# A change to a kernel

A Trainium2 kernel in raw Bass for eight cores. Each change is traced through the code before it is run; then its result is given, and at the end why.

## The inputs

From the reference program:

~~~python
kernel_name = 'mk_vit_tower_cls_d2_tok_img256_r4_586269'
~~~

The reference program's inputs, by name, type and shape, before any split over the cores:

~~~text
x: float32 [128, 64, 64, 3]
cls_tok: float32 [1, 1, 64]
L0_tok_fc0_w: float32 [3, 32]
L0_tok_fc0_b: float32 [32]
L0_tok_ln0_g: float32 [32]
L0_tok_ln0_b: float32 [32]
L0_tok_w1r: float32 [4, 32, 32, 12, 12]
L0_tok_w1i: float32 [4, 32, 32, 12, 12]
L0_tok_w2r: float32 [4, 32, 32, 12, 12]
L0_tok_w2i: float32 [4, 32, 32, 12, 12]
L0_tok_conv_w: float32 [4, 32, 32]
L0_tok_conv_b: float32 [4, 32]
L0_tok_ln_g: float32 [4, 32]
L0_tok_ln_b: float32 [4, 32]
L0_tok_fc1_w: float32 [32, 128]
L0_tok_fc1_b: float32 [128]
L0_tok_fc2_w: float32 [128, 64]
L0_tok_fc2_b: float32 [64]
L0_tok_fc3_w: float32 [64, 1]
L0_tok_fc3_b: float32 [1]
L0_attn_w_qkv: float32 [192, 64]
L0_attn_w_proj: float32 [64, 64]
L0_attn_b_proj: float32 [64]
L0_attn_rel_bias: float32 [127]
L0_ffn_gamma: float32 [64]
L0_ffn_beta: float32 [64]
L0_ffn_Wr: float32 [64, 8]
L0_ffn_br: float32 [8]
L0_ffn_W1: float32 [8, 64, 128]
L0_ffn_b1: float32 [8, 128]
L0_ffn_W2: float32 [8, 128, 64]
L0_ffn_b2: float32 [8, 64]
L1_attn_t: float32 [4]
L1_attn_w_qkv: float32 [64, 384]
L1_attn_mem_kv: float32 [2, 4, 32, 4]
L1_attn_w_out: float32 [128, 64]
L1_attn_b_out: float32 [64]
L1_attn_g_out: float32 [64]
L1_attn_g_pre: float32 [64]
L1_ffn_W1: float32 [64, 256]
L1_ffn_b1: float32 [256]
L1_ffn_Wg: float32 [256, 8]
L1_ffn_bg: float32 [8]
L1_ffn_Wd: float32 [8, 256, 64]
L1_ffn_bd: float32 [8, 64]
~~~

## The kernel

This version passes the check below. Parts that the changes do not touch are left out, as marked.

~~~python
from contextlib import ExitStack
import numpy as np
import concourse.bass as bass
from concourse import mybir
ALU = mybir.AluOpType
ACT = mybir.ActivationFunctionType
AX = mybir.AxisListType
F32 = mybir.dt.float32
BF16 = mybir.dt.bfloat16
F16 = mybir.dt.float16
SIDE = 64
CH = 32
LAYERS = 4
# ... lines 14 to 20 left out
NCH = QCOLS // CHUNK
HALF_NCH = NCH // 2
VAR_ROWS = HALF_NCH * WQ
# ... lines 24 to 69 left out
    half = np.repeat([1.0, -1.0], 64)
# ... lines 71 to 75 left out
def token_tower(nc, io, nq, bank, sem, sb, dram, tok):
    SLOTS = (LAYERS + 1) * nq
# ... lines 78 to 120 left out
    VARS = 64
    var_eps = sb("var_eps", [128, VARS], F32)
    rstd = [sb(f"rstd{n}", [128, VARS], F32) for n in range(2)]
    newton = sb("newton", [128, VARS], F32)
    SCALES = 3
    scale = [sb(f"scale{n}", [128, CHUNK], F32) for n in range(SCALES)]
    last_w, spare_w = mix_w[(LAYERS - 1) % 2], mix_w[LAYERS % 2]
    rows16 = rows[:].bitcast(F16)
    H1, H2, FC3_PAIRS = 8, 8, 4
    hidden1_full = [rows[:, b * CHUNK:(b + 1) * CHUNK] for b in range(H1)]
    hidden2_full = [last_w[:, b * CHUNK:(b + 1) * CHUNK] for b in range(H2)]
    logits = last_w[:, H2 * CHUNK:(H2 + 1) * CHUNK]
    tok_rows = last_w[:, (H2 + 1) * CHUNK:(H2 + 1) * CHUNK + 2 * SIDE]
    STACKS, UNIT = 3, 2 * CHUNK
    WEIGHT_PIECES = 4
    EARLY_UNITS = 2
    UNITS = QCOLS // UNIT
    stacked = [place[:].bitcast(F16)[0:STACK, n * WQ * UNIT:(n + 1) * WQ * UNIT]
               for place, n in ((spare_w, 0), (spare_w, 1), (variants, 0))]
    fc0_w = half_inv[1][0:XROWS, 0:2 * NCH * 128]
    raw = {}
    for place, group in ((dev, (("fc0_w", XROWS, NCH * 128),)),
                         (spec_y[:].bitcast(F32), (("conv_w", 128, LAYERS * 128), ("fc1_w", STACK, 128)))):
        at = 0
        for name, p, cols in group:
            raw[name] = place[0:p, at:at + cols]
            at += cols
    PASSES = ((0, 0), (1, 0), (0, 1))
    def product(out, left, right, start=True, stop=True):
        for n, (a, b) in enumerate(PASSES):
            mm = nc.tensor.matmul(out, left(a), right(b), start=start and n == 0, stop=stop and n == 2)
        return mm
    turn_ps, inv_ps, conv_ps = (bank[0], bank[1]), (bank[2], bank[3]), (bank[4], bank[5])
    logit_ps, bias_ps = bank[5], bank[7]
    var_ps = [bank[6][:, 0:VARS], bank[7][:, 0:VARS]]
    names = ("first_in norm_in late_in early_step fc0_ready late_step fold_w centered vary_done vary_act vary_dve spec_stored "
             "mixed_loaded tok_stored x_loaded x_high x_split "
             "inv_half_ps inv_half_high inv_half conv_done dev_ready square_ready var_added "
             "var_read rstd_step rstd_ready rstd_stored cls_stored normed gelu_done "
             "h_high h_ready rows_in fy_done fy_high fy_taken "
             "fw_done fw_act fw_dve mix_done mix_act mix_low bias_ps "
             "fc1_done fc1_act fc2_done fc2_act fc3_done logit_taken tok_turned tok_ready")
    s = {n: sem(n) for n in names.split()}
    stacked_in = [sem(f"stacked_in{n}") for n in range(STACKS)]
    scale_in = [sem(f"scale_in{n}") for n in range(SCALES)]
    weights_in = [[sem(f"weights{n}_in{piece}") for piece in range(WEIGHT_PIECES)] for n in range(2)]
    stack_loads = 16 * 3 * WQ
    spec_v = spec[:].rearrange("p (m n) -> p m n", n=QI)
    vary_v = variants[:].rearrange("p (m r s n) -> p r s m n", r=2, s=2, n=QI)
    stage_v = stage[:].bitcast(F16).rearrange("p (f g k n e) -> p e f k g n", f=KY // 4, k=KX, n=QI, e=2)
    stage_out = stage[:].rearrange("p (f r c) -> p r f c", f=KY // 4, r=2)
    loads = {"first_in": [(sign[:], "sign"), (raw["fc0_w"], "fc0_w"), (center[:], "center"), (bias_in[:], "bias_in")],
             "norm_in": [(mean_sel[:], "mean_sel"), (ident[:], "ident"),
                         (gain[:], "gain"), (shift[:], "shift")],
             "late_in": [(fwd_y[:], "fwd_y"), (fwd_w[:], "fwd_w"), (to_real[:], "to_real"),
                         (to_imag[:], "to_imag"), (inv_w[:], "inv_w"), (inv_y[:], "inv_y")]
             + [(raw[n], n) for n in ("conv_w", "fc1_w")] + [(fc2_w[:], "fc2_w"), (fc3_sel[:], "fc3_sel")]
             + [(fc1_b[:], "fc1_b"), (fc2_b[:], "fc2_b"), (fc3_b[:], "fc3_b")]}
    n_loads = {group: 16 * len(v) for group, v in loads.items()}
    def half_view(g, part, f):
        return half_inv[g % 2][:].rearrange("p (h x e j) -> p h e x j", h=2, x=WQ * 4, e=8)[:, part, 2 * f:2 * f + 2]
    def spec_y_view(part, f):
        return spec_y[:].rearrange("p (h e c k) -> p h c e k", h=2, k=KX, c=CH)[:, part, 8 * f:8 * f + 8]
    def mix_out(f):
        return inv_ps[f % 2][:, f // 2 * KX * NV * QI:(f // 2 + 1) * KX * NV * QI]
    def has_inverse(g):
        return nq <= g < SLOTS
    def has_forward(g):
        return 0 <= g < FORWARD
    def inverses(g, t, late):
        return (INVERSE_AT if g <= FORWARD else LAST_INVERSE_AT).get((t, late), ()) if has_inverse(g + 2) else ()
    def has_last_modes(g):
        return g == FORWARD - 1
    def conv_bank(g, t):
        return conv_ps[t % 2 if g <= FORWARD + 1 else 0]
    def dev_chunk(g, t):
        n = (NCH * g + t) % DEVS
        return dev[:, n * CHUNK:(n + 1) * CHUNK]
    TURN_AT = {4: 0, 5: 1, 6: 2, 7: 3}
    MIX_AT = {(0, 0): ((1, 0),), (0, 1): ((1, 1),), (1, 0): ((2, 0),), (1, 1): ((2, 1),)}
    FIRST_MIX_AT = NCH - 1
    FORWARD_Y_AT = {(1, 1): 0, (2, 0): 1, (2, 1): 2, (3, 0): 3}
    FORWARD_W_AT = 4
    VARY_AT = {5: 0, 6: 1}
    INVERSE_AT = {(5, 1): (0,), (6, 0): (1,), (6, 1): (2,), (7, 0): (3,)}
# ... lines 206 to 212 stand in the diff
    WEIGHTS_AT = {1: 0, 2: 1}
    STACK_AT = {2: (0, 3), 4: (1, 0), 5: (1, 1), 7: (1, 2)}
    PAIRS = NCH * WQ // 2
    CONV_STEPS, LATE_STEPS = 5, 7
    FC2_LAG, FC3_LAG = 3, 5
    HEAD_SLOTS = PAIRS + FC3_LAG
    FC3_GROUPS = PAIRS // FC3_PAIRS
    def pairs_at(t):
        return range(HEAD_SLOTS * t // NCH, HEAD_SLOTS * (t + 1) // NCH)
    FC2_BEFORE = pairs_at(6)[0] - FC2_LAG
    FOLDS = 6
    MIX_FILLS = KY // 4
    MIX_ORDER = (0, 2, 1)
    def sp_program(sp):
        def load_x(g):
            if g >= 1:
                sp.wait_ge(s["x_split"], g)
            sp.dma_start(x_in, io["x"][g]).then_inc(s["x_loaded"], 16)
        def load_weights(layer, piece):
            n = MODES * CH // WEIGHT_PIECES
            sp.dma_start(mix_w[layer % 2][:, piece * n:(piece + 1) * n], io["mix_w"][layer][:, piece * n:(piece + 1) * n]
                         ).then_inc(weights_in[layer % 2][piece], 16)
        def store_rstd(g, half):
            sp.wait_ge(s["rstd_ready"], 2 * g + half + 1)
            if g > 0:
                sp.wait_ge(s["normed"], NCH * (g - 1) + HALF_NCH * (half + 1))
            for k in range(COPIES):
                sp.dma_start(rstd_dram[half][:, k].rearrange("r (u e) -> u r e", e=VARS), rstd[half][:]
                             ).then_inc(s["rstd_stored"], 16)
        def load_scale(n):
            g, t = divmod(n, NCH)
            half, c = divmod(t, HALF_NCH)
            sp.wait_ge(s["rstd_stored"], 16 * COPIES * (2 * g + half + 1))
            if n >= SCALES:
                sp.wait_ge(s["normed"], n + 1 - SCALES)
            sp.dma_start(scale[n % SCALES][:], rstd_dram[half, c * WQ:(c + 1) * WQ].rearrange(
                "q k x -> (q k) x").unsqueeze(1).to_broadcast([WQ * COPIES, CH // COPIES, CHUNK])).then_inc(scale_in[n % SCALES], 16)
        def store_modes(g):
            sp.wait_ge(s["mix_low"], len(MIX_BANKS) * (g + 1))
            dst = spec_dram[g % nq].rearrange("(r f j) (o c) -> r f (j o) c", r=2, j=4, o=CH)
            for r in range(2):
                sp.dma_start(dst[r].rearrange("f p c -> p f c"), stage_out[:, r]).then_inc(s["spec_stored"], 16)
        def load_mixed(g):
            sp.wait_ge(s["spec_stored"], 32 * (g - nq + 1))
            if g > nq:
                sp.wait_ge(s["inv_half_ps"], D_FILLS * (g - nq))
            sp.dma_start(mixed[:], spec_dram[g % nq].rearrange("r (a c) -> (r a) c", a=4)
                         ).then_inc(s["mixed_loaded"], 16)
        def turn(g, f):
            sp.wait_ge(s["h_ready"], NCH * g + 2 * f + 2)
            if g > 0:
                sp.wait_ge(s["fy_done"], A_FILLS * g)
            for e in range(2):
                at = e * QCOLS + f * TURN
                sp.dma_start(rows16[:, at:at + TURN].rearrange("p (b r) -> p b r", r=128),
                             hidden[g % nq][:, at:at + TURN], transpose=True).then_inc(s["rows_in"], 16)
        def store_tokens(i):
            sp.wait_ge(s["tok_ready"], i + 1)
            for e in range(2):
                sp.dma_start(tok[i, e], tok_rows[64 * e:64 * e + 64, :].rearrange(
                    "p (a w) -> p a w", a=2)).then_inc(s["tok_stored"], 16)
        def stack(i, k):
            n = UNITS * i + k
            sp.wait_ge(s["h_ready"], NCH * FORWARD + 2 * (n + 1))
            if n == 0:
                sp.wait_ge(s["mix_done"], MIX_FILLS * (FORWARD - nq))
            if n == EARLY_UNITS:
                sp.wait_ge(s["mix_done"], MIX_FILLS * FORWARD)
            if n >= STACKS:
                sp.wait_ge(s["fc1_done"], 2 * WQ * (n - STACKS + 1))
            for part, e in enumerate((0, 1, 0)):
                for q in range(WQ):
                    sp.dma_start(stacked[n % STACKS][part * CH:(part + 1) * CH, q * UNIT:(q + 1) * UNIT],
                                 hidden[i][q * CH:(q + 1) * CH, e * QCOLS + k * UNIT:e * QCOLS + (k + 1) * UNIT]
                                 ).then_inc(stacked_in[n % STACKS], 16)
        load_x(0)
        for group in ("first_in", "norm_in"):
            for t, name in loads[group]:
                sp.dma_start(t, io[name]).then_inc(s[group], 16)
        load_x(1)
# ... lines 293 to 296 left out
        for g in range(-1, SLOTS):
# ... lines 298 to 301 left out
            for t in range(NCH):
                if 0 <= NCH * g + t + AHEAD < NCH * SLOTS:
                    load_scale(NCH * g + t + AHEAD)
                if t in STORE_AT:
                    of, half = (g, 1) if STORE_AT[t] == 0 else (g + 1, 0)
                    if 0 <= of < SLOTS:
                        store_rstd(of, half)
# ... lines 309 to 328 left out
    def pe_program(pe):
# ... lines 330 to 347 left out
        def add_var(g, t):
# ... lines 349 to 351 left out
            half, n = divmod(t, HALF_NCH)
            if n == 0 and g > 0:
                pe.wait_ge(s["var_read"], 2 * g + half - 1)
            for x in range(2):
                row = x * VAR_ROWS + n * WQ
                for j in range(4):
                    c = (t % SQ) * CHUNK + j * 2 * VARS + x * VARS
                    mm = nc.tensor.matmul(var_ps[half][CH * j:CH * (j + 1), :],
                                          mean_sel[:, CH - WQ - row:2 * CH - WQ - row], squares[:, c:c + VARS],
                                          start=(n == 0 and x == 0), stop=(n == HALF_NCH - 1 and x == 1))
# ... lines 362 to 393 left out
        def forward_y(g, f):
# ... lines 395 to 400 left out
            elif g > 0:
# ... lines 402 to 445 left out
        def head(i, pairs):
# ... lines 447 to 462 left out
            def fc2(v):
# ... lines 464 to 466 left out
                if i == 0 and v == FC2_BEFORE:
                    pe.wait_ge(s["inv_half"], D_FILLS * (SLOTS - nq))
# ... lines 469 to 518 left out
        for g in range(-1, SLOTS):
            following = g + 1 < SLOTS
# ... lines 521 to 541 left out
    def act_program(act):
# ... lines 543 to 573 left out
            act.activation(spec_y_view(0, f), turn_ps[f % 2][:, 0:8 * 2 * SK].rearrange(
                "p (c e k) -> p c e k", c=8, k=KX), ACT.Copy).then_inc(s["fy_high"], 1)
        def take_variants(g, h):
            ps = turn_ps[0][:, 0:HALF * QI].rearrange("p (m n) -> p m n", n=QI)
            act.wait_ge(s["vary_done"], 4 * g + 2 * h + 1)
            act.activation(vary_v[:, 0, 0, h * HALF:(h + 1) * HALF], ps, ACT.Copy)
            act.activation(vary_v[:, 1, 1, h * HALF:(h + 1) * HALF], ps, ACT.Copy, scale=sign[:, 0:1]
                           ).then_inc(s["vary_act"], 1)
        def take_spectra(g, f):
            sv = spec[:].rearrange("p (q k m e) -> p k m q e", q=KY, k=KX, m=2)
            ks = B_SETS[f]
            act.wait_ge(s["fw_done"], B_FILLS * g + f + 1)
            pv = inv_ps[f][:, 0:len(ks) * 2 * RK].rearrange(
                "p (k m r q) -> p k m r q", m=2, r=2, q=KY)
            for r in range(2):
                cp = act.activation(sv[64 * r:64 * r + 64, ks[0]:ks[-1] + 1, :, :, 0],
                                    pv[0:64, :, :, r, :], ACT.Copy)
            cp.then_inc(s["fw_act"], 1)
        def take_mix(g, b):
            fs = MIX_BANKS[b]
            act.wait_ge(s["mix_done"], MIX_FILLS * g + (2, 3)[b])
            if b == 0 and g > 0:
                act.wait_ge(s["spec_stored"], 32 * g)
            for f in fs:
                op = act.activation(stage_v[:, 0, f], mix_out(f).rearrange("p (k g n) -> p k g n", k=KX, n=QI), ACT.Copy)
            op.then_inc(s["mix_act"], 1)
        def head(i, pairs):
            def gelu1(u):
                act.wait_ge(s["fc1_done"], 2 * PAIRS * i + u + 1)
                if 2 * PAIRS * i + u >= H1:
                    act.wait_ge(s["fc2_done"], (2 * PAIRS * i + u - H1) // 2 + 1)
                act.activation(hidden1_full[u % H1], turn_ps[u % 2][:], ACT.Gelu, bias=fc1_b[:],
                               scale=1 / W_SCALE).then_inc(s["fc1_act"], 1)
            def gelu2(v):
                act.wait_ge(s["fc2_done"], PAIRS * i + v + 1)
                if PAIRS * i + v >= H2:
                    act.wait_ge(s["fc3_done"], (PAIRS * i + v - H2) // FC3_PAIRS + 1)
                act.activation(hidden2_full[v % H2], inv_ps[v % 2][:], ACT.Gelu, bias=fc2_b[:]).then_inc(s["fc2_act"], 1)
            for v in pairs:
                if FC2_LAG <= v < PAIRS + FC2_LAG:
                    gelu2(v - FC2_LAG)
                if v < PAIRS:
                    gelu1(2 * v)
                    gelu1(2 * v + 1)
        for g in range(-1, SLOTS):
            following = g + 1 < SLOTS
            for t in range(NCH):
                if g >= 0:
                    gelu_high(g, t)
                if following:
                    square(g + 1, t)
                if has_forward(g - 2) and not has_last_modes(g - 2) and t == 2:
                    take_mix(g - 2, 0)
                if has_forward(g - 1) and t == 2:
                    spec_y_high(g - 1, 0)
                if has_forward(g - 2) and not has_last_modes(g - 2) and t == 2:
                    take_mix(g - 2, 1)
                if has_forward(g - 1):
                    if t == 2:
                        spec_y_high(g - 1, 1)
                    if t == 3:
                        spec_y_high(g - 1, 2)
                        spec_y_high(g - 1, 3)
                    if t == FORWARD_W_AT:
                        take_spectra(g - 1, 0)
                        take_spectra(g - 1, 1)
                    if t in VARY_AT:
                        take_variants(g - 1, VARY_AT[t])
                for late in range(2):
                    for f in inverses(g, t, late):
                        half_high(g + 2, f)
                if g > FORWARD:
                    head(g - FORWARD - 1, pairs_at(t))
            if has_forward(g - 1) and has_last_modes(g - 1):
                for b in range(len(MIX_BANKS)):
                    take_mix(g - 1, b)
        head(nq - 1, range(HEAD_SLOTS))
    def dve_program(dve):
        def root_op(g, half, k):
            n = 2 * g + half
# ... lines 654 to 659 stand in the diff
                dve.wait_ge(s["var_read"], n + 1)
                if g > 0:
# ... lines 662 to 684 stand in the diff
                "p (e x j) -> p e x j", e=2, x=WQ * 4), half_view(g, 0, f), ALU.subtract
                              ).then_inc(s["inv_half"], 1)
        def deviation(g, t):
            P = g // nq
            dve.wait_ge(s["conv_done"], 8 * g + t + 1)
            if NCH * g + t >= DEVS:
                dve.wait_ge(s["h_ready"], NCH * g + t + 1 - DEVS)
            dve.tensor_scalar(dev_chunk(g, t), conv_bank(g, t)[:],
                              1 / W_SCALE, bias[:, P:P + 1], ALU.mult, ALU.add
                              ).then_inc(s["dev_ready"], 1)
        def normalize(g, t):
            n = NCH * g + t
            dve.wait_ge(scale_in[n % SCALES], 16 * (n // SCALES + 1))
            d = dev_chunk(g, t)
            dve.tensor_tensor(d, d, scale[n % SCALES][:], ALU.mult).then_inc(s["normed"], 1)
        def spec_y_low(g, f):
            dve.wait_ge(s["fy_high"], A_FILLS * g + f + 1)
            dve.tensor_tensor(spec_y_view(1, f), turn_ps[f % 2][:, 0:8 * 2 * SK].rearrange(
                "p (c e k) -> p c e k", c=8, k=KX), spec_y_view(0, f), ALU.subtract
                              ).then_inc(s["fy_taken"], 1)
        def take_spectra(g, f):
            sv = spec[:].rearrange("p (q k m e) -> p k m q e", q=KY, k=KX, m=2)
            ks = B_SETS[f]
            dve.wait_ge(s["fw_done"], B_FILLS * g + f + 1)
            pv = inv_ps[f][:, 0:len(ks) * 2 * RK].rearrange(
                "p (k m r q) -> p k m r q", m=2, r=2, q=KY)
            for r in range(2):
                cp = dve.tensor_copy(sv[64 * r:64 * r + 64, ks[0]:ks[-1] + 1, :, :, 1],
                                     pv[64:128, :, :, r, :])
            cp.then_inc(s["fw_dve"], 1)
        def mix_low(g, b):
            fs = MIX_BANKS[b]
            dve.wait_ge(s["mix_act"], len(MIX_BANKS) * g + b + 1)
            for f in fs:
                op = dve.tensor_tensor(stage_v[:, 1, f], mix_out(f).rearrange("p (k g n) -> p k g n", k=KX, n=QI),
                                       stage_v[:, 0, f], ALU.subtract)
            op.then_inc(s["mix_low"], 1)
        def take_variants(g, h):
            ps = turn_ps[1][:, 0:HALF * QI].rearrange("p (m n) -> p m n", n=QI)
            dve.wait_ge(s["vary_done"], 4 * g + 2 * h + 2)
            dve.tensor_copy(vary_v[:, 1, 0, h * HALF:(h + 1) * HALF], ps)
            dve.tensor_scalar(vary_v[:, 0, 1, h * HALF:(h + 1) * HALF], ps, sign[:, 1:2], None, ALU.mult
                              ).then_inc(s["vary_dve"], 1)
        def take_logits(i):
            dve.wait_ge(s["fc3_done"], FC3_GROUPS * (i + 1))
            if i > 0:
                dve.wait_ge(s["tok_turned"], i)
            dve.tensor_scalar(logits, logit_ps[:], fc3_b[:], None, ALU.add).then_inc(s["logit_taken"], 1)
        def take_tokens(i):
            dve.wait_ge(s["tok_turned"], i + 1)
            if i > 0:
                dve.wait_ge(s["tok_stored"], 32 * i)
            for j in range(2):
                for odd in range(2):
                    cp = dve.tensor_copy(
                        tok_rows.rearrange("p (a t o j h e) -> p o j a h t e", a=2, o=2, j=2, h=2, e=2)[:, odd, j],
                        logit_ps[:].rearrange("p (a j o h x) -> p o j a h x", a=2, j=2, o=2, h=2)[
                            :, odd, j, :, :, 0:NCH].rearrange("p a h (t e) -> p a h t e", e=2))
            cp.then_inc(s["tok_ready"], 1)
        def fold_step(name, sem, count, k):
            wv = raw[name].rearrange("p (b o) -> p b o", o=CH)
            p, blocks = wv.shape[0], wv.shape[1]
            sums = col_sum[0:p, 0:blocks]
            if k > 0:
                dve.wait_ge(s[sem], count + k)
            if k == 0:
                op = dve.tensor_reduce(sums, wv, AX.X, ALU.add)
            elif k == 1:
                op = dve.tensor_scalar(sums, sums, 1.0 / CH, None, ALU.mult)
            else:
                op = dve.tensor_tensor(wv, wv, sums.unsqueeze(2).to_broadcast([p, blocks, CH]), ALU.subtract)
            op.then_inc(s[sem], 1)
        def high_weights(w, name):
            return dve.tensor_scalar(w[:, 0:w.shape[1] // 2], raw[name], W_SCALE, None, ALU.mult)
        def low_weights(w, name):
            half = w.shape[1] // 2
            return dve.scalar_tensor_tensor(out=w[:, half:], in0=raw[name], scalar=W_SCALE, in1=w[:, 0:half],
                                            op0=ALU.mult, op1=ALU.subtract)
        def late_weights(t):
            if t == 0:
                dve.wait_ge(s["late_in"], n_loads["late_in"])
            if t < 3:
                fold_step("conv_w", "late_step", 0, t)
            elif t == 3:
                dve.wait_ge(s["late_step"], 3)
                high_weights(conv_w[:], "conv_w").then_inc(s["late_step"], 1)
            elif t == 4:
                dve.wait_ge(s["late_step"], 4)
                low_weights(conv_w[:], "conv_w").then_inc(s["late_step"], 1)
            elif t == 5:
                dve.tensor_scalar(fc1_w[:], raw["fc1_w"], W_SCALE, None, ALU.mult).then_inc(s["late_step"], 1)
                dve.wait_ge(s["late_step"], CONV_STEPS + 1)
                low = slice(2 * CH, STACK)
                dve.scalar_tensor_tensor(out=fc1_w[low, :], in0=raw["fc1_w"][low, :], scalar=W_SCALE,
                                         in1=fc1_w[low, :], op0=ALU.mult, op1=ALU.subtract
                                         ).then_inc(s["late_step"], 1)
        dve.wait_ge(s["first_in"], n_loads["first_in"])
        for k in range(3):
            fold_step("fc0_w", "early_step", 0, k)
        dve.wait_ge(s["early_step"], 3)
        high_weights(fc0_w, "fc0_w").then_inc(s["early_step"], 1)
        dve.wait_ge(s["early_step"], 4)
        low_weights(fc0_w, "fc0_w").then_inc(s["fc0_ready"], 1)
        dve.wait_ge(s["bias_ps"], 1)
        dve.tensor_copy(bias[:], bias_ps[:, 0:LAYERS + 1]).then_inc(s["early_step"], 1)
        dve.wait_ge(s["early_step"], 5)
        def root_ops(g, t, steps):
            of, half = (g, 1) if t < HALF_NCH else (g + 1, 0)
            if 0 <= of < SLOTS:
                for k in steps:
                    root_op(of, half, k)
        for g in range(-1, SLOTS):
            following = g + 1 < SLOTS
            for t in range(NCH):
                if t == FORWARD_W_AT and has_forward(g - 1):
# ... lines 800 to 811 stand in the diff
                    spec_y_low(g - 1, 0)
                if has_forward(g - 2) and not has_last_modes(g - 2) and t == 2:
                    mix_low(g - 2, 1)
                if has_forward(g - 1):
                    if t == 2:
                        spec_y_low(g - 1, 1)
                    if t == 3:
                        spec_y_low(g - 1, 2)
# ... lines 820 to 827 stand in the diff
                for late in range(2):
                    for f in inverses(g, t, late):
                        half_low(g + 2, f)
                if g == 0:
                    late_weights(t)
                if g > FORWARD:
                    if t == 0 and g > FORWARD + 1:
                        take_logits(g - FORWARD - 2)
                    if t == 1 and g > FORWARD + 1:
                        take_tokens(g - FORWARD - 2)
            if has_forward(g - 1) and has_last_modes(g - 1):
                for b in range(len(MIX_BANKS)):
                    mix_low(g - 1, b)
        take_logits(nq - 2)
        take_tokens(nq - 2)
# ... lines 843 to 848 stand in the diff
            wv = mix_w[layer % 2][:, piece * n * CH:(piece + 1) * n * CH].rearrange("p (m o) -> p m o", o=CH)
            fold = w_fold[:].rearrange("p (m o) -> p m o", o=CH // 2)
            if part == 0:
                pool.wait_ge(weights_in[layer % 2][piece], 16 * (layer // 2 + 1))
                if 4 * layer + piece > 0:
                    pool.wait_ge(s["centered"], 4 * layer + piece)
                pool.tensor_tensor(fold, wv[:, :, 0:16], wv[:, :, 16:32], ALU.add).then_inc(s["fold_w"], 1)
            elif part < 5:
                w = 16 >> part
                pool.wait_ge(s["fold_w"], b + part)
                pool.tensor_tensor(fold[:, :, 0:w], fold[:, :, 0:w], fold[:, :, w:2 * w], ALU.add
                                   ).then_inc(s["fold_w"], 1)
            elif part == 5:
                pool.wait_ge(s["fold_w"], b + 5)
                pool.tensor_tensor(fold[:, :, 0:1], fold[:, :, 0:1],
                                   sign[:, 2:3].unsqueeze(2).to_broadcast([128, n, 1]), ALU.mult
                                   ).then_inc(s["fold_w"], 1)
            elif part == 6:
                pool.wait_ge(s["fold_w"], b + 6)
                pool.tensor_tensor(wv, wv, fold[:, :, 0:1].to_broadcast([128, n, CH]), ALU.subtract
                                   ).then_inc(s["centered"], 1)
        def low_h(g, t):
            pool.wait_ge(s["h_high"], 8 * g + t + 1)
            state = hidden[g % nq]
            pool.tensor_tensor(state[:, QCOLS + t * CHUNK:QCOLS + (t + 1) * CHUNK],
                               dev_chunk(g, t),
                               state[:, t * CHUNK:(t + 1) * CHUNK], ALU.subtract
                               ).then_inc(s["h_ready"], 1)
        def split_x(g):
            pool.wait_ge(s["x_loaded"], 16 * (g + 1))
            if g >= 2:
                pool.wait_ge(s["conv_done"], 8 * (g - 1))
            pair = x16[g % 2]
            pool.tensor_tensor(pair[:, 0:CHUNK], x_in, sign[0:XROWS, 3:4].to_broadcast([XROWS, CHUNK]),
                               ALU.mult).then_inc(s["x_high"], 1)
            pool.wait_ge(s["x_high"], g + 1)
            pool.tensor_tensor(pair[:, CHUNK:2 * CHUNK], x_in, pair[:, 0:CHUNK], ALU.subtract
                               ).then_inc(s["x_split"], 1)
        pool.wait_ge(s["first_in"], n_loads["first_in"])
        split_x(0)
        split_x(1)
        for g in range(-1, SLOTS):
            layer, quad = divmod(g + 1, nq)
# ... lines 892 to 897 stand in the diff
                    center_weights(layer, 2 * quad + piece, part + 1)
            if g + 3 < nq:
                split_x(g + 3)
    return s, sp_program, pe_program, act_program, dve_program, pool_program
D = 64
SEQ = SIDE + 1
HEADS, HD = 8, 8
WIN = 64
EXPERTS = 8
HID = 128
LHEADS, LHD, MEM = 4, 32, 4
KEYS = SEQ + MEM
CORES = 8
IMAGES = 128
PER_CORE = IMAGES // CORES
ROWS = 104
def tail_constants(rows):
    c = {}
    c["head_rows"] = np.kron(np.eye(HEADS), np.ones((HD, 1)))
    c["pair_mask"] = np.kron(np.eye(2), np.ones((WIN, HD))).reshape(2 * WIN, 1, 2 * HD) * np.ones((1, 4, 1))
    c["context_mask"] = np.kron(np.eye(LHEADS), np.ones((LHD, LHD))) * LHD ** -0.5
    c["mem_ident"] = np.broadcast_to(np.eye(MEM)[:, None, :], (MEM, PER_CORE, MEM))
    c["expert_no"] = np.broadcast_to(np.arange(EXPERTS), (rows, EXPERTS))
    return {k: np.ascontiguousarray(np.asarray(v, np.float32).reshape(v.shape[0], -1)) for k, v in c.items()}
def token_transformer(nc, io, bank, sem, sb, tower_done, tokens, out):
    NIMG = tokens.shape[0] // SEQ
    NTOK = NIMG * SEQ
    NT = NTOK // ROWS
    XC = NT * D
    assert NT * ROWS == NTOK
    h = sb("tok_h", [ROWS, XC], F32)
    x = sb("tok_x", [ROWS, XC], F32)
    area = [sb(f"area{n}", [128, NTOK + (NIMG * MEM if n == 0 else 0)], F32) for n in range(4)]
    y, y_last = area[3][0:ROWS, 0:XC], area[0][0:ROWS, 0:XC]
    stat = sb("stat", [ROWS, 6 * NT], F32)
    seed = sb("tok_seed", [ROWS, NT], mybir.dt.int32)
    small = sb("small", [128, 6 * NT * EXPERTS], F32)
    keys_ex = sb("keys_ex", [128, 4 * 512], F32)
    work = sb("work", [128, 2 * 512], F32)
    wide = sb("wide", [128, 2 * 512], F32)
    values_sb = sb("values", [128, 4 * D], F32)
    narrow = sb("narrow", [128, 4 * 128], F32)
    q_sums = sb("q_sums", [128, 4 * LHEADS], F32)
    sums = sb("sums", [128, 2 * 32], F32)
    shapes = {k: io[k].shape for k in (
        "head_rows pair_mask context_mask mem_ident expert_no ident a_wq a_wk a_wv a_wproj a_bproj a_rel "
        "a_rel1 b_gamma b_beta b_wr b_br b_w1 b_b1 b_w2 b_b2 c_wq c_wk c_wv c_wout c_bout c_gout c_gpre "
        "d_w1 d_b1 d_wg d_bg d_wd d_bd").split()}
    groups = {"all": "ident expert_no", "a": "head_rows pair_mask a_wq a_wk a_wv a_wproj a_bproj a_rel a_rel1",
              "b": "b_gamma b_beta b_wr b_br b_w1 b_b1 b_w2 b_b2",
              "c": "context_mask c_wq c_wk c_wv c_wout c_bout c_gout c_gpre",
              "d": "d_w1 d_b1 d_wg d_bg d_wd d_bd"}
    groups = {g: v.split() for g, v in groups.items()}
    W = {}
    size = {g: sum(int(np.prod(shapes[k][1:])) for k in v) for g, v in groups.items()}
    w_all = sb("w_all", [128, size["all"]], F32)
    for g, v in groups.items():
        at = 0
        tile = w_all if g == "all" else sb("w_" + g, [128, size[g]], F32)
        for k in v:
            n = int(np.prod(shapes[k][1:]))
            W[k] = tile[0:shapes[k][0], at:at + n]
            at += n
    LOW_ROW, BIAS_ROWS = 32, 64
    ones_row = sb("ones_row", [BIAS_ROWS, ROWS], F16)
    bias16 = {k: sb("bias16_" + k, [BIAS_ROWS, EXPERTS * D], F16) for k in ("b_b2", "d_bd")}
    SPLITS = "b_w1 b_w2 b_b2 d_w1 d_wd d_bd".split()
    w16 = {}
    STACKED = {k: sb("stacked_" + k, [2 * D, W[k].shape[1]], F16) for k in ("b_w1", "d_w1")}
    for k in SPLITS:
        if k in bias16:
            continue
        n = W[k].shape[1]
        pair = sb("w16_" + k, [shapes[k][0], 2 * n], F16)
        w16[k] = [pair[:, e * n:(e + 1) * n] for e in range(2)]
    RING = 4
    hid32 = [sb(f"hid32_{n}", [HID, 512], F32) for n in range(RING)]
    hid16 = [sb(f"hid16_{n}", [HID, 2 * 512], F16) for n in range(RING)]
    x16 = sb("tok_x16", [2 * D, NTOK], F16)
    gate16 = [sb(f"gate16_{n}", [HID, 2 * NTOK], F16) for n in range(2)]
# ... lines 978 to 1393 left out
    def dve_program(dve, dry=False):
# ... lines 1395 to 1410 left out
        def inverse_root(v, r):
            link(lambda: V.tensor_scalar(seed[:], v.bitcast(mybir.dt.int32), 1, None, ALU.logical_shift_right))
            link(lambda: V.tensor_scalar(r.bitcast(mybir.dt.int32), seed[:], -1.0, float(0x5F3759DF),
                                         ALU.mult, ALU.add))
            for _ in range(3):
# ... lines 1416 to 1418 left out
                link(lambda: V.scalar_tensor_tensor(out=r, in0=st[4], scalar=1.5, in1=r,
                                                    op0=ALU.add, op1=ALU.mult))
        def layer_norm(dst, src, spare):
            link(lambda: V.tensor_reduce(st[0], src, AX.X, ALU.add))
# ... lines 1423 to 1425 left out
            link(lambda: V.tensor_reduce(st[1], spare, AX.X, ALU.add))
            link(lambda: V.tensor_scalar(st[1], st[1], 1.0 / D, EPS, ALU.mult, ALU.add))
# ... lines 1428 to 1432 left out
        def rms_norm(dst, src, spare, gain):
            link(lambda: V.tensor_tensor(spare, src, src, ALU.mult))
            link(lambda: V.tensor_reduce(st[1], spare, AX.X, ALU.add))
# ... lines 1436 to 1451 left out
        def soft(n):
# ... lines 1453 to 1457 left out
            link(lambda: V.scalar_tensor_tensor(out=L, in0=bank[n % 2][:].rearrange("p (h k) -> p h k", h=HEADS),
                                                scalar=HD ** -0.5, in1=rel, op0=ALU.mult, op1=ALU.add))
# ... lines 1460 to 1469 left out
        def norm(n):
# ... lines 1471 to 1473 left out
            link(lambda: V.tensor_reduce(z, L, AX.X, ALU.add))
# ... lines 1475 to 1504 left out
        link(lambda: V.tensor_scalar(lg, bank[3][0:NIMG, 0:HEADS], HD ** -0.5, W["a_rel1"][:, 0:1],
                                     ALU.mult, ALU.add))
# ... lines 1507 to 1513 left out
        link(lambda: V.tensor_reduce(zs, ez, AX.X, ALU.add))
        link(lambda: V.tensor_scalar(z8, em, zs, None, ALU.mult))
        link(lambda: V.tensor_tensor(z8, z8, p, ALU.add))
# ... lines 1517 to 1523 left out
        def add_rows(g, bias, target, done, ps):
# ... lines 1525 to 1527 left out
            link(lambda: V.tensor_tensor(r, r, t3(bank[g % 2][0:ROWS, 0:n * D]), ALU.add))
            do(lambda: V.tensor_tensor(r, r, wide_row(bias, n), ALU.add), done)
# ... lines 1530 to 1536 left out
        link(lambda: V.tensor_tensor(xv, xv, wide_row(W["b_beta"], NT), ALU.add))
# ... lines 1538 to 1545 left out
        def first_max(oh, values, m):
            link(lambda: V.tensor_reduce(m, values, AX.X, ALU.max))
            link(lambda: V.tensor_tensor(tmp, values, bc(m, EXPERTS), ALU.is_equal))
            link(lambda: V.tensor_scalar(oh, en, -float(EXPERTS), None, ALU.add))
# ... lines 1550 to 1552 left out
        def route_in(bias):
            link(lambda: V.tensor_tensor(L, t3(bank[2][0:ROWS, 0:NE], EXPERTS), wide_row(bias, NT), ALU.add))
# ... lines 1555 to 1557 left out
        link(lambda: V.scalar_tensor_tensor(out=L, in0=one1, scalar=-3.0e38, in1=L, op0=ALU.mult, op1=ALU.add))
# ... lines 1559 to 1562 left out
        link(lambda: V.tensor_scalar(st[0], small[0:ROWS, 0:NT], 1.0, None, ALU.add))
# ... lines 1564 to 1568 left out
        link(lambda: V.tensor_tensor(wgt, wgt, tmp, ALU.add))
        do(lambda: V.engine_nop(), "route_done")
        def combine(t, ps, taken, yv=yv):
# ... lines 1572 to 1574 left out
            do(lambda: V.tensor_reduce(yv[:, t], w.rearrange("p (e d) -> p d e", e=EXPERTS), AX.X, ALU.add),
# ... lines 1576 to 1581 left out
        link(lambda: V.tensor_tensor(h[:], h[:], y, ALU.add))
# ... lines 1583 to 1603 left out
        def q_norm(f):
            qv, m = q_parts(f)
            wait("q_exp", f + 1)
            link(lambda: V.tensor_reduce(m, qv, AX.X, ALU.add))
# ... lines 1608 to 1618 left out
        def contexts(n):
# ... lines 1620 to 1622 left out
            link(lambda: V.tensor_reduce(z, src, AX.X, ALU.add))
# ... lines 1624 to 1642 left out
        for g in range(NG):
            n = min(8, NT - 8 * g)
            wait("w_ps", g + 1)
            do(lambda: V.tensor_tensor(xv[:, 8 * g:8 * g + n], t3(bank[g % 2][0:ROWS, 0:n * D]),
                                       wide_row(W["c_bout"], n), ALU.add), "w_taken")
        wait("w_taken", NG)
        link(lambda: V.tensor_tensor(h[:], h[:], y, ALU.add))
        rms_norm(xv, xv, yv, W["c_gout"])
        link(lambda: V.tensor_tensor(h[:], h[:], x[:], ALU.add))
# ... lines 1652 to 1663 left out
        link(lambda: V.tensor_reduce(st[0], L, AX.X, ALU.add))
# ... lines 1665 to 1674 left out
        do(lambda: V.tensor_tensor(h[:], h[:], y_last, ALU.add), "stage_done")
# ... lines 1676 to 1779 left out
def build(nc, io, out, nq):
    with ExitStack() as ctx:
# ... lines 1782 to 1786 left out
        with ExitStack() as first:
            tower = token_tower(
                nc, io, nq, bank, sem, lambda n, sh, dt: first.enter_context(nc.sbuf_tensor(n, sh, dt)),
# ... lines 1790 to 1833 left out
~~~

## The check

Each version is built for the chip and then run in the instruction-level simulator with its race detector on. The run must end, and the outputs must be finite and agree with the reference within bounds. A version can fail by a data race, a semaphore race, a deadlock, NaN or inf, wrong values, a read of memory that it has not written, or a refusal by the build. The simulator fills memory that was never written with NaN and refuses most reads of bytes that still belong to an earlier tile.

## Change 1, to the kernel above

~~~diff
--- before.py
+++ after.py
@@ -206,7 +206,6 @@
     LAST_INVERSE_AT = {(6, 0): (0, 1), (6, 1): (2, 3)}
     MIX_BANKS = ((0, 2), (1,))
     ROOT_OPS = 10
-    ROOT_FIRST = 5
     STORE_AT = {1: 0, HALF_NCH + 1: 1}
     AHEAD = SCALES - 1
     MODES_AT, TOKENS_AT = 3, 3
@@ -654,6 +653,8 @@
             root = rstd[half][:]
             if k == 0:
                 dve.wait_ge(s["var_added"], HALF_NCH * (n + 1))
+                if n > 0:
+                    dve.wait_ge(s["rstd_ready"], n)
                 dve.tensor_scalar(var_eps[:], var_ps[half], EPS, None, ALU.add).then_inc(s["var_read"], 1)
                 return
             if k == 1:
@@ -662,23 +663,7 @@
                     dve.wait_ge(s["rstd_stored"], 16 * COPIES * (n - 1))
                 op = dve.tensor_scalar(root.bitcast(mybir.dt.int32), var_eps[:].bitcast(mybir.dt.int32), -0.5,
                                        float(0x5F1FFFF9), ALU.mult, ALU.add)
-            else:
-                dve.wait_ge(s["rstd_step"], (ROOT_OPS - 2) * n + k - 1)
-            if k in (2, 5):
-                op = dve.tensor_tensor(newton[:], root, root, ALU.mult)
-            elif k == 3:
-                op = dve.scalar_tensor_tensor(out=newton[:], in0=newton[:], scalar=-0.703952253, in1=var_eps[:],
-                                              op0=ALU.mult, op1=ALU.mult)
-            elif k in (4, 9):
-                op = dve.scalar_tensor_tensor(out=root, in0=newton[:], scalar=1.681914091 if k == 4 else 1.875,
-                                              in1=root, op0=ALU.add, op1=ALU.mult)
-            elif k == 6:
-                op = dve.tensor_tensor(newton[:], newton[:], var_eps[:], ALU.mult)
-            elif k == 7:
-                op = dve.tensor_scalar(var_eps[:], newton[:], 0.375, -1.25, ALU.mult, ALU.add)
-            elif k == 8:
-                op = dve.tensor_tensor(newton[:], newton[:], var_eps[:], ALU.mult)
-            op.then_inc(s["rstd_ready" if k == ROOT_OPS - 1 else "rstd_step"], 1)
+            op.then_inc(s["rstd_step"], 1)
         def half_low(g, f):
             dve.wait_ge(s["inv_half_high"], D_FILLS * (g - nq) + f + 1)
             dve.tensor_tensor(half_view(g, 1, f), inv_ps[f % 2][0:SK * QI, :].rearrange(
@@ -800,12 +785,10 @@
                     spec_y_low(g - 1, 3)
                 if g >= 0:
                     normalize(g, t)
-                if t % HALF_NCH == 1:
-                    root_ops(g, t, range(ROOT_FIRST, ROOT_OPS))
                 if following:
                     deviation(g + 1, t)
                 if t % HALF_NCH == 0:
-                    root_ops(g, t, range(1))
+                    root_ops(g, t, range(2))
                 if has_forward(g - 2) and not has_last_modes(g - 2) and t == 2:
                     mix_low(g - 2, 0)
                 if has_forward(g - 1) and t == 2:
@@ -820,8 +803,6 @@
                     if t == FORWARD_W_AT:
                         take_spectra(g - 1, 0)
                         take_spectra(g - 1, 1)
-                if t % HALF_NCH == 0:
-                    root_ops(g, t, range(1, ROOT_FIRST))
                 if has_forward(g - 1):
                     if t in VARY_AT:
                         take_variants(g - 1, VARY_AT[t])
@@ -843,6 +824,24 @@
         take_logits(nq - 1)
         take_tokens(nq - 1)
     def pool_program(pool):
+        def root_rest(g, half):
+            n = 2 * g + half
+            root = rstd[half][:]
+            for k in range(2, ROOT_OPS):
+                pool.wait_ge(s["rstd_step"], (ROOT_OPS - 2) * n + k - 1)
+                if k in (2, 5):
+                    op = pool.tensor_tensor(newton[:], root, root, ALU.mult)
+                elif k == 3:
+                    op = pool.scalar_tensor_tensor(out=newton[:], in0=newton[:], scalar=-0.703952253, in1=var_eps[:],
+                                                   op0=ALU.mult, op1=ALU.mult)
+                elif k in (4, 9):
+                    op = pool.scalar_tensor_tensor(out=root, in0=newton[:], scalar=1.681914091 if k == 4 else 1.875,
+                                                   in1=root, op0=ALU.add, op1=ALU.mult)
+                elif k == 7:
+                    op = pool.tensor_scalar(var_eps[:], newton[:], 0.375, -1.25, ALU.mult, ALU.add)
+                else:
+                    op = pool.tensor_tensor(newton[:], newton[:], var_eps[:], ALU.mult)
+                op.then_inc(s["rstd_ready" if k == ROOT_OPS - 1 else "rstd_step"], 1)
         def center_weights(layer, piece, part):
             b = FOLDS * (4 * layer + piece)
             n = MODES // 4
@@ -892,6 +891,10 @@
             for t in range(NCH):
                 if g >= 0:
                     low_h(g, t)
+                if t % HALF_NCH == 0:
+                    of, half = (g, 1) if t == 0 else (g + 1, 0)
+                    if 0 <= of < SLOTS:
+                        root_rest(of, half)
                 if layer < LAYERS and quad < 2:
                     piece, part = divmod(2 * t, NCH)
                     center_weights(layer, 2 * quad + piece, part)
~~~

### Trace

1. Hunks in order.
 - Constants: `ROOT_FIRST = 5` is deleted.
 - `root_op` k=0: a DVE wait `rstd_ready >= n` is added when n > 0.
 - `root_op` k=2..9: removed from DVE. k=1 always increments `rstd_step`.
 - DVE loop: `root_ops(g, t, range(2))` at t=0 and t=4. The later calls for `range(1, ROOT_FIRST)` and, at t%4==1, `range(ROOT_FIRST, ROOT_OPS)` are gone.
 - Pool: new `root_rest(g, half)` runs k=2..9 on `newton`, `var_eps` and `rstd[half]`.
 - Pool loop: `root_rest` is called after `low_h(g, t)` at t=0 and t=4, before `center_weights`.
 - No buffer, bank or semaphore is added.

2. Names. Do any printed lines still use `ROOT_FIRST`? Both of its uses were in the removed DVE calls. `newton`, `var_eps`, `rstd` and `ROOT_OPS` are all in the enclosing function's scope. In `root_op`, k=0 returns and k=1 binds `op`. No other k reaches it, because `root_ops` is called with `range(2)` only.

3. Counts on `rstd_step`. For each n, DVE k=1 adds one and Pool k=2..8 add seven, so eight = ROOT_OPS-2.
 - n=0: k=2 waits 1 (k=1 done), k=3 waits 2, and so on; k=9 waits 8, after k=8. k=9 raises `rstd_ready` to 1.
 - n=1: k=2 waits 9, which is DVE's k=1; k=9 waits 16.
 - n=5: k=2 waits 41 and k=9 waits 48.
 The counts match one for one.

4. Can an increment of another kind meet those waits? Two engines now raise `rstd_step`. DVE k=1 of n would have to land while Pool is inside n-1. Before it, DVE k=0 holds on `dve.wait_ge(s["rstd_ready"], n)`, which is met only by k=9 of n-1, itself behind k=8. A DVE wait blocks later instructions on that queue, so k=1 of n cannot issue early. At every moment at most one increment of `rstd_step` is outstanding.

5. `var_eps`. Writers: DVE k=0, Pool k=7. Readers: DVE k=1, Pool k=3, 6, 8.
 - k=1 follows k=0 on one engine, and the DVE drain does not make a read after write safe. The retained `dve.wait_ge(s["var_read"], n + 1)` orders them.
 - Pool k=3 waits `8n+2`, which includes k=1's increment. k=1 comes after k=0, so the write is visible.
 - Pool k=7 overwrites after k=6 completed (wait 8n+6). k=8 waits 8n+7.
 - The next k=0 overwrites after `rstd_ready >= n+1` in its own numbering, hence after k=8. This added wait covers the reuse across engines.

6. `newton`. Pool alone touches it. The Trainium skill's GPSIMD page warns that consecutive Pool instructions are no barrier between Q7 cores. Here every operand covers partitions 0..127, so each core rereads its own 16 partitions. Each op also waits on its predecessor's completion. Across n, k=2 of n+1 waits 8(n+1)+1, which lies behind k=9 of n through k=0 and k=1.

7. `rstd[half]`. k=1 writes it and Pool k=2, 4, 5, 9 read or rewrite it, each behind its predecessor. `store_rstd` waits `rstd_ready >= n+1`, now raised by Pool's k=9. The next write to the same half is k=1 of n+2, which waits `rstd_stored >= 16*COPIES*((n+2)-1)`, that is, n+1 complete sets of stores, including those of n. For g=0 there is no earlier use of either half. The guard `if g > 0` therefore suffices.

8. PSUM. Pool may not touch PSUM. `var_ps[half]` is read only at k=0, still on DVE. `root_rest` has only SBUF operands, and its first access is `root`.

9. Operand legality. Pool receives `tensor_tensor`, `tensor_scalar` with immediates, and `scalar_tensor_tensor` with immediates, all fp32. The bitcast integer seed stays on DVE. The shapes [128, 64] match. The printed passing Pool code uses only `tensor_tensor`, even for multiplication by a constant column of `sign`. Is `scalar_tensor_tensor` refused on Pool? The Trainium skill does not say; the restriction it names concerns start partitions, and all of these start at 0. This stays open as a risk, with nothing in the code that shows a refusal.

10. Deadlock, first trips. NCH is 8 (`TURN_AT` reaches 7, and `conv_done` counts 8 per g).
 - g=-1: at t=4 DVE finishes `deviation(0, 4)`, then root (0,0), n=0, waits `var_added >= 4`. Those are the first four chunks, already deviated. Pool skips `low_h` and t=0 (of = -1), then waits at t=4 for `rstd_step >= 1`. It previously ran ahead here. What it holds back is `center_weights` and later `split_x(2)`. x 0 and 1 were split before the loop, so conv for g=0 proceeds.
 - g=0, t=0: DVE `normalize(0,0)` needs scale 0, from rstd n=0, which Pool finished at g=-1, t=4. DVE then does `deviation(1,0)`, then k=0 for n=1, waiting `var_added >= 8` and `rstd_ready >= 1`. Pool does `low_h(0,0)`, which needs only chunk 0 normalised, and then n=1.

11. Middle trip, g=4, t=4. DVE `normalize(4,4)` needs rstd n=9, already made by Pool at g=4, t=0. So k=0's new wait `rstd_ready >= 10` for n=10 is already implied by that normalise. Pool's `low_h(4,4)` depends on `normalize(4,4)`, which is before the root call on DVE. Pool then sits until k=1. The next `low_h` on Pool, `low_h(4,5)`, needs `normalize(4,5)`, which is after k=1 on DVE in any case. No cycle arises from `h_ready`.

12. Could `deviation(g+1, t)` need an `h_ready` that Pool now withholds? It waits `8(g+1)+t+1-DEVS`. The value of DEVS is in left-out lines. The deviation at t precedes k=0 of that t, and Pool's `low_h(g, t)` precedes `root_rest`, so with DEVS >= 8 the required chunk is at most (g, t). It was already needed there.

13. Does the wait for weights close a loop? PE mixing waits are left out. Layer weights are centred in iterations g+1 = nq*layer and the one after, and mixing first occurs in the iteration after these, at `FIRST_MIX_AT = NCH - 1`. Pool's root wait at t needs `add_var` of chunks already squared, not a later mix. `split_x(g+3)` stays at the end of iteration g, for use in iteration g+2. PE lines are unseen, but DVE already blocked at the same points on the same `var_added`.

14. k=1 moved ahead of `mix_low` and `spec_y_low`. Its `rstd_stored` wait at n=2g+1 covers stores of n-2, issued by SP in iteration g-1 at t=1; at n=2g+2 it covers (g,0), issued in iteration g-1 at t=5. `normalize(g,0)` already needed the latter. SP's `store_modes` wait on `mix_low` comes later.

15. Last trips. At g=SLOTS-1, t=0 both engines handle (g,1). At t=4 `of` = SLOTS is skipped on both sides. The pairs of calls agree in number and order.

16. Values. Formulas, constants and operand order match the removed branches: k=6 and k=8 in `else` are the same multiplication. All floats are fp32.

17. Weighing. The riskiest new access is DVE k=0's overwrite of `var_eps`, which Pool still reads up to k=8; `dve.wait_ge(s["rstd_ready"], n)` closes it. The remaining doubt is a refusal of `scalar_tensor_tensor` on Pool, and after that a cycle through unseen PE lines. The forecast is a pass.

Verdict before the run: it passes the check (chance of passing: 70 in 100).

### Result

The version was refused by the build.

~~~text
ValueError: I-16463: Engine Pool is invalid for TensorScalarPtr instruction. Must be DVE. A scalar_tensor_tensor runs only on the Vector engine (DVE), and the compiler refuses the program. Use nc.vector.scalar_tensor_tensor
  line 1820, in build: @block.gpsimd
  line 1822, in _: tower[5](pool)
  line 897, in pool_program: root_rest(of, half)
  line 835, in root_rest: op = pool.scalar_tensor_tensor(out=newton[:], in0=newton[:], scalar=-0.703952253, in1=var_eps[:],
~~~

## Trying a fix

Step 9 left open whether Pool refuses `scalar_tensor_tensor`, and the build does: line 835, the branch `k == 3` reached from line 897. The branch `k in (4, 9)` holds the same slip. This repair keeps both products on Pool without the fused form, with `ROOT_OPS` counting the added instructions.

~~~diff
--- before.py
+++ after.py
@@ -206,5 +206,5 @@
     LAST_INVERSE_AT = {(6, 0): (0, 1), (6, 1): (2, 3)}
     MIX_BANKS = ((0, 2), (1,))
-    ROOT_OPS = 10
+    ROOT_OPS = 12
     STORE_AT = {1: 0, HALF_NCH + 1: 1}
     AHEAD = SCALES - 1
@@ -830,13 +830,13 @@
             for k in range(2, ROOT_OPS):
                 pool.wait_ge(s["rstd_step"], (ROOT_OPS - 2) * n + k - 1)
-                if k in (2, 5):
+                if k in (2, 6):
                     op = pool.tensor_tensor(newton[:], root, root, ALU.mult)
-                elif k == 3:
-                    op = pool.scalar_tensor_tensor(out=newton[:], in0=newton[:], scalar=-0.703952253, in1=var_eps[:],
-                                                   op0=ALU.mult, op1=ALU.mult)
-                elif k in (4, 9):
-                    op = pool.scalar_tensor_tensor(out=root, in0=newton[:], scalar=1.681914091 if k == 4 else 1.875,
-                                                   in1=root, op0=ALU.add, op1=ALU.mult)
-                elif k == 7:
+                elif k == 4:
+                    op = pool.tensor_scalar(newton[:], newton[:], -0.703952253, 1.681914091, ALU.mult, ALU.add)
+                elif k in (5, 11):
+                    op = pool.tensor_tensor(root, newton[:], root, ALU.mult)
+                elif k == 10:
+                    op = pool.tensor_scalar(newton[:], newton[:], 1.875, None, ALU.add)
+                elif k == 8:
                     op = pool.tensor_scalar(var_eps[:], newton[:], 0.375, -1.25, ALU.mult, ALU.add)
                 else:
~~~

Pool now receives only `tensor_tensor` and `tensor_scalar`. For each n, k=1 and Pool k=2 to 10 raise `rstd_step` by ten, which is `ROOT_OPS - 2`; k=11 raises `rstd_ready`. Rounding moves slightly. The risks are a refusal of `tensor_scalar` on Pool, whose instruction may share the refused class, and a deadlock through left-out PE or SP lines, since DVE now waits for Pool. Neither is visible in printed code, so a pass is the likelier result. Chance of passing: 72 in 100.

The patched version passed the check.

The run confirms that this build accepts `tensor_scalar` on Pool and that the new counts close; the patched version was not run on a chip. The patch cures the fault for the check and keeps the whole root after the seed on Pool, at the price of two more instructions and waits per root.

## Why change 1 failed

The rule comes from the message: a `scalar_tensor_tensor` runs only on the Vector engine, and for Pool the compiler refuses the program. The instruction form and its engine decide this, whatever the operands and semaphores are.

Before the change the same forms stood in `root_op` on `dve`, the engine that the rule asks for. The change moved them to `pool` and kept their form.

On a chip. The build refuses this version, so no program exists and nothing reaches a chip.

The trace in hindsight. Step 9 went wrong. It asked "Is `scalar_tensor_tensor` refused on Pool?" and answered that there was "nothing in the code that shows a refusal". The doubt was named but given too little weight, and the forecast rested on a pass.

The printed code gave evidence. Before the change, the printed uses of `scalar_tensor_tensor` are all on the Vector engine: `low_weights`, `late_weights`, the removed root steps, and the `V.` calls of the tail. The printed Pool compute is all `tensor_tensor`, even where a column of `sign` only scales, as in `sign[:, 2:3]` and `sign[0:XROWS, 3:4]`. Step 9 noticed this and drew nothing from it. The pattern is a warning rather than a proof: by it `tensor_scalar` on Pool was equally untried, and the patched version uses that form and passes.

Step 14 also misstates a move. It says that k=1 moved ahead of `mix_low` and `spec_y_low`. In the DVE loop k=1 runs only at t=0 and t=4, while the `mix_low` and `spec_y_low` calls printed after it in the loop over t run at t=2 and t=3. What k=1 newly precedes is `take_spectra` at t=4. The slip has no part in the refusal.

Steps 3, 5 and 7 hold on a recount: eight increments of `rstd_step` per n in the failing version, `rstd_ready >= n` ahead of the overwrite of `var_eps`, and a `rstd_stored` wait that covers the stores of n-2. The run of the patched version showed no second fault behind the refusal.

To carry over. When compute moves from the Vector engine to Pool, check each instruction form against what Pool accepts before tracing semaphores. In this build `scalar_tensor_tensor` is Vector-only. It either stays on the Vector engine or is replaced on Pool by forms that the build accepts there, as the patch does with `tensor_tensor` and `tensor_scalar`, with the step counts redone where the number of instructions changes.
